# A change to a kernel

A Trainium2 kernel in raw Bass for eight cores. Each change is traced through the code before it is run; then its result is given, and at the end why.

## The inputs

From the reference program:

~~~python
kernel_name = 'mk_vit_tower_postln_d2_tok_img1024_r4_f86a9c'
~~~

The reference program's inputs, by name, type and shape, before any split over the cores:

~~~text
x: float32 [32, 3, 96, 96]
L0_tok_W: float32 [256, 768]
L0_tok_b: float32 [256]
L0_tok_cls_token: float32 [1, 1, 256]
L0_tok_pos_embedding: float32 [1, 37, 256]
L0_attn_q_heads: float32 [256, 256]
L0_attn_k_heads: float32 [256, 256]
L0_attn_v_heads: float32 [256, 256]
L0_attn_output_proj: float32 [256, 256]
L0_ffn_Wr: float32 [8, 256]
L0_ffn_We: float32 [8, 256, 256]
L1_attn_w_q: float32 [16, 64, 256]
L1_attn_w_k: float32 [16, 64, 256]
L1_attn_w_v: float32 [16, 64, 256]
L1_attn_w_o: float32 [1024, 256]
L1_ffn_w_gate: float32 [1024, 256]
L1_ffn_w_up: float32 [1024, 256]
L1_ffn_w_down: float32 [256, 1024]
~~~

## The kernel

This version passes the check below. Parts that the changes do not touch are left out, as marked.

~~~python
from contextlib import ExitStack
import numpy as np
import concourse.bass as bass
from concourse import mybir
F32 = mybir.dt.float32
F32R = mybir.dt.float32r
BF16 = mybir.dt.bfloat16
U32 = mybir.dt.uint32
ALU = mybir.AluOpType
ACT = mybir.ActivationFunctionType
AX = mybir.AxisListType
B, SIDE, PATCH, CH = 32, 96, 16, 3
CORES, PAIRS = 8, 2
PER_SIDE = SIDE // PATCH
S = PER_SIDE * PER_SIDE + 1
IMG = B // CORES // PAIRS
IMAGES = PAIRS * IMG
SLOT = 64
GT = SLOT * (IMG - 1) + S
T = IMAGES * S
TS = IMAGES * SLOT
D = 256
PD = CH * PATCH * PATCH
KP = PD // 128
KD = D // 128
# ... lines 26 to 31 left out
E = 8
CAP = int(S * 2 / E * 1.5) + 1
FF = 1024
KF = FF // 128
# ... lines 36 to 39 left out
WARM_NOPS = 60
WARM_Q = 4
WARM_NORM = 6
WARM_YS = 3
# ... lines 44 to 50 stand in the diff
PLACES = 32
TAKEN = 100.0
CHUNKS = (2, 2, 1, 1)
CHUNK_AT = tuple(sum(CHUNKS[:i]) for i in range(len(CHUNKS) + 1))
# ... lines 55 to 57 left out
C_PLACE = C_IOTA + E
C_WR = C_PLACE + CAP
C_ALL = C_WR + KD * E
X_CLS = KD * S
X_TOKB = X_CLS + KD
X_HALF = X_TOKB + KD
# ... lines 64 to 72 stand in the diff
    ("qk1", 6, 0), ("qk1", 7, 1), ("s1", 1, 2, 3), ("pt1", 0, 6, 7), ("v1", 2, 4), ("v1", 3, 5), ("ot1", 0, 0, 1),
    ("pt1", 1, 2, 3), ("wsum", 2, 4), ("y1t", 0, 6), ("y1t", 1, 7), ("ot1", 1, 4, 5), ("y1", 0, 6), ("y1", 1, 7),
    ("xqt", 0, 0), ("gu", 0, 1), ("gu", 1, 2), ("gu", 2, 3), ("gu", 3, 4), ("xqt", 1, 5),
    ("gu", 4, 0), ("gu", 6, 7), ("gu", 5, 1), ("gu", 7, 2), ("hqt", 0, 3), ("hqt", 1, 4), ("down", 0, 1), ("hqt", 2, 5), ("hqt", 3, 0),
    ("down", 1, 7))
BANKS_OF = {f[0:2]: f[2:] for f in FILLINGS}
KINDS = list(dict.fromkeys(f[0] for f in FILLINGS))
def vit_tower(nc, consts, xw, qk0w, v0w, o0w, we, qk1w, v1w, o1w, wg, wu, wd, out):
    ctx = ExitStack()
    with ctx:
        def sb(name, shape, dt=F32):
            return ctx.enter_context(nc.sbuf_tensor(name, shape, dt))
        def of_pairs(name, shape, dt=F32):
            return [sb(f"{name}_{g}", shape, dt) for g in range(PAIRS)]
        def sem(name):
            return ctx.enter_context(nc.semaphore(name))
        cst = sb("cst", [128, C_ALL])
        ident = cst[:, 0:128]
        mask_f = cst[0:GT, C_MASK:C_MASK + S]
        before_f = cst[0:GT, C_BEFORE:C_BEFORE + GT]
        iota = cst[0:GT, C_IOTA:C_IOTA + E]
        place_of = cst[0:GT, C_PLACE:C_PLACE + CAP]
        wr_t = cst[:, C_WR:C_WR + KD * E].rearrange("p (k e) -> p k e", k=KD)
# ... lines 96 to 98 left out
        ones = sb("ones", [128, 128])
# ... lines 100 to 124 left out
        we_raw = sb("we_raw", [128, KD * E * D])
        we_t = we_raw[:, :].rearrange("p (u k n) -> p u k n", u=E // 2, k=KD)
# ... lines 127 to 140 left out
        q0, k0_of = sb("q0", [128, KD, T]), sb("k0_of", [128, 2, KD, T])
        v0 = sb("v0", [128, IMAGES, HP, 2 * (D0 + 1)])
        p = [sb(f"p_{b}", [GT, 16, SLOT]) for b in range(2)]
        pt = sb("pt", [GT, 16, 2 * SLOT])
        nmax = [sb(f"nmax_{b}", [GT, 2, 8]) for b in range(2)]
        psums = [sb(f"psums_{b}", [GT, 16]) for b in range(2)]
        pshare = [sb(f"pshare_{b}", [GT, 16]) for b in range(2)]
        rsum = of_pairs("rsum", [GT, H])
# ... lines 149 to 155 stand in the diff
        xs = sb("xs", [128, PAIRS, KD, E, PLACES])
        ys = of_pairs("ys", [128, 2, D])
        top = sb("top", [GT, PAIRS, 8])
        top_at = sb("top_at", [GT, PAIRS, 8], U32)
        top_atf = sb("top_atf", [GT, PAIRS, 2])
        onehot = sb("onehot", [GT, PAIRS, 2, E])
        chosen = sb("chosen", [GT, PAIRS, E], BF16)
        gap = sb("gap", [GT, PAIRS])
        egap = sb("egap", [GT, PAIRS])
        esum = sb("esum", [GT, PAIRS])
        share = sb("share", [GT, PAIRS])
        gate1 = sb("gate1", [GT, PAIRS, E])
        gate2 = sb("gate2", [GT, PAIRS, E])
        gates = sb("gates", [GT, PAIRS, E])
        h3 = of_pairs("h3", [GT, D])
        h2 = of_pairs("h2", [GT, D])
        h2t = sb("h2t", [128, KD, TS])
        h2t_hi = of_pairs("h2t_hi", [128, KD, GT], F32R)
        h2t_lo = of_pairs("h2t_lo", [128, KD, GT], F32R)
        y1t = sb("y1t", [128, KD, IMAGES * SLOT])
        o1t = sb("o1t", [128, KO, IMAGES * SLOT])
        lack = of_pairs("lack", [GT, D])
        nh3 = of_pairs("nh3", [GT, D])
        cmax = of_pairs("cmax", [GT, 1])
        cmax127 = of_pairs("cmax127", [GT, 1])
        xstep = of_pairs("xstep", [GT, 1])
        xscale = of_pairs("xscale", [GT, 1])
        xstep2 = of_pairs("xstep2", [GT, 1])
        hstep = of_pairs("hstep", [GT, 1])
        hstep127 = of_pairs("hstep127", [GT, 1])
        hleast = of_pairs("hleast", [GT, 1])
        xqt = of_pairs("xqt", [128, KD, GT], BF16)
# ... lines 188 to 194 left out
        hmax = of_pairs("hmax", [GT, 1])
        hsize = of_pairs("hsize", [GT, 1])
        hscale = of_pairs("hscale", [GT, 1])
        ystep = of_pairs("ystep", [GT, 1])
        xgu = of_pairs("xgu", [GT, 1])
        yunit = of_pairs("yunit", [GT, 1])
        hqt = of_pairs("hqt", [128, KF, GT], BF16)
        res = of_pairs("res", [128, D])
        stats = of_pairs("stats", [GT, 4, 6])
        mv = of_pairs("mv", [GT, 4, 2])
        var_eps = of_pairs("var_eps", [GT, 4])
        rstd = of_pairs("rstd", [GT, 4])
# ... lines 207 to 213 stand in the diff
        v1w_hi_ready, v1w_lo_ready = sem("v1w_hi_ready"), sem("v1w_lo_ready")
        whole_h2t, h2t_ready = sem("whole_h2t"), sem("h2t_ready")
        o1t_ready = sem("o1t_ready")
        nmax_ready, p_exp = [sem("nmax0_ready"), sem("nmax1_ready")], [sem("p0_exp"), sem("p1_exp")]
# ... lines 218 to 223 left out
        ones_ready, ones_b_ready = sem("ones_ready"), sem("ones_b_ready")
# ... lines 225 to 227 left out
        winv_ready, gu_sq_ready, gu_size_ready = sem("winv_ready"), sem("gu_sq_ready"), sem("gu_size_ready")
        wround, wclip, wq_ready = sem("wround"), sem("wclip"), sem("wq_ready")
        rsum_ready = sem("rsum_ready")
        ln_stats = sem("ln_stats")
# ... lines 232 to 237 stand in the diff
        esum_ready, share_ready = sem("esum_ready"), sem("share_ready")
        gate1_ready, gate2_ready = sem("gate1_ready"), sem("gate2_ready")
        cmax_ready, cmax127_ready, xstep_ready, xscale_ready = sem("cmax_ready"), sem("cmax127_ready"), sem("xstep_ready"), sem("xscale_ready")
        hstep127_ready, hleast_ready = sem("hstep127_ready"), sem("hleast_ready")
# ... lines 242 to 249 left out
        def bank_of(kind, n=0):
            return banks[BANKS_OF[kind, n][0]]
        def half_banks(kind, n):
            b = BANKS_OF[kind, n][0]
# ... lines 254 to 256 left out
        def drained_when(kind, n):
            if kind == "k0":
                return drained[kind], 2
            if kind in ("v0", "xs"):
                return drained[kind], 2
            if kind == "ye":
# ... lines 263 to 268 stand in the diff
                return h2_ready, n + 1
            if kind == "gu":
                return (relu_ready, hid_ready)[n % 2], n // 2 + 1
            if kind == "wsum":
                return wmean_ready, n + 1
            if kind == "ot1":
                return o1t_ready, 2 * n + 2
            return drained[kind], n + 1
        claimed = []
        holders = {i: [] for i in range(8)}
        def claim(pe, kind, n=0):
            want = FILLINGS[len(claimed)]
            assert want[0:2] == (kind, n), f"{kind} {n} out of order"
            claimed.append((kind, n))
            for held in dict.fromkeys(h for i in want[2:] for h in holders[i]):
                if held[0] in ("pt0", "pt1"):
                    pe.wait_ge(pt_even[int(held[0][2])], held[1] + 1)
                    pe.wait_ge(pt_odd[int(held[0][2])], held[1] + 1)
                else:
                    pe.wait_ge(*drained_when(*held))
            for i in want[2:]:
                holders[i] = [(kind, n)]
            return bank_of(kind, n)
# ... lines 292 to 300 left out
        def rows(ps, n, width=GT):
            return ps[:, 0:n * width].rearrange("p (k t) -> p k t", k=n)
# ... lines 303 to 312 left out
        def ot1_ps(b, a):
            return psum[:, BANKS_OF["ot1", b][a], 0:4 * PAIRS * S].rearrange("p (k g s) -> p k g s", k=4, s=S)
# ... lines 315 to 318 left out
        def _(sp):
            for i in range(len(CHUNKS)):
                c = slice(i and X_AT + CHUNK_AT[i] * (T + D), X_AT + CHUNK_AT[i + 1] * (T + D))
                sp.dma_start(space_xw[:, c], blocks(xw, 128 * c.start, c.stop - c.start)).then_inc(w_in[f"xw{i}"], 16)
            for i, kind in ((1, "k0"), (0, "q0")):
                c = slice(i * D, (i + 1) * D)
                sp.dma_start(qk0w_t[:, :, c], blocks(qk0w, 128 * KD * D * i, KD * D).rearrange("p (k n) -> p k n", k=KD)).then_inc(w_in[kind], 16)
            sp.dma_start(cst[:, :], consts).then_inc(w_in["const"], 16)
            sp.dma_start(v0w_t, v0w).then_inc(w_in["v0"], 16)
            sp.dma_start(o0w_t, o0w).then_inc(w_in["o0"], 16)
            sp.dma_start(v1w_raw, v1w).then_inc(w_in["v1"], 16)
            for j in range(4):
                c = slice(1024 * j, 1024 * j + 1024)
                sp.dma_start(we_raw[:, c], we[:, c]).then_inc(w_in[f"we{j}"], 16)
            sp.dma_start(ff_raw[0][:, :], wg).then_inc(w_in["gate"], 16)
            sp.dma_start(qk1w_t[:, :, 0:W1], qk1w[:, :, 0:W1]).then_inc(w_in["qk1a"], 16)
            sp.dma_start(ff_raw[1][:, :], wu).then_inc(w_in["up"], 16)
            sp.dma_start(qk1w_t[:, :, W1:], qk1w[:, :, W1:]).then_inc(w_in["qk1b"], 16)
            sp.dma_start(ff_raw[2][:, :], wd).then_inc(w_in["down"], 16)
            sp.dma_start(o1w_raw, o1w).then_inc(w_in["o1"], 16)
# ... lines 339 to 343 left out
        def _(pe):
            def mm(o, l, r, first=True, last=True):
                return nc.tensor.matmul(o, l, r, start=first, stop=last)
# ... lines 347 to 350 left out
            def flip(ps, src, blocks, size=128, id_=None, step=GT):
                for i in range(blocks):
                    last = nc.tensor.transpose(ps[0:size, i * step:i * step + GT], src[:, i * size:(i + 1) * size],
                                               (ident if id_ is None else id_)[0:GT, 0:GT])
                return last
            def keep_warm(n, bank):
                for _ in range(n):
                    mm(bank[:, :].rearrange("p (r n) -> p r n", r=4), ones_b[:, :], ones_b[:, :].unsqueeze(1).to_broadcast([128, 4, 128]))
# ... lines 359 to 363 left out
            def embed():
                ps = [claim(pe, "tok", m) for m in range(KD)]
                for i in range(len(CHUNKS)):
                    pe.wait_ge(w_in[f"xw{i}"], 16)
                    for m in range(KD):
                        for k in range(CHUNK_AT[i], CHUNK_AT[i + 1]):
                            last = mm(ps[m][:, 0:T], tokw_t[:, k, m * 128:(m + 1) * 128], x_in[:, k, :], k == 0, k == KP - 1)
                            if k == KP - 1:
                                last.then_inc(full["tok"], 1)
            def project0(kind, at):
                ps = claim(pe, kind)
                pe.wait_ge(w_in[kind], 16)
                for k in range(KD):
                    pe.wait_ge(drained["tok"], k + 1)
# ... lines 378 to 381 left out
                last.then_inc(full[kind], 1)
            def values0():
                ps = claim(pe, "v0")
                pe.wait_ge(w_in["v0"], 16)
# ... lines 386 to 391 left out
                last.then_inc(full["v0"], 1)
            def tile_of(kind, b, z, a, x, n):
                return psum[side(a), BANKS_OF[kind, b][z], x * S:(x + n) * S].rearrange("p (x s) -> p x s", s=S)
            def masks(layer, b):
                kind = f"s{layer}"
                claim(pe, kind, b)
                ps = half_banks(kind, b)
                for z in range(2):
                    mm(ps[:, z], ident_b[0:GT, 0:GT], mask_b[:, :].unsqueeze(1).to_broadcast([GT, 4 * PAIRS, S]), True, False)
            def scores0(b):
                if b == 0:
                    pe.wait_ge(drained["q0"], 1)
                    pe.wait_ge(drained["k0"], 2)
                for i in range(IMAGES):
                    for z in range(2):
                        r = slice(64 * b + 32 * z, 64 * b + 32 * z + 32)
                        for t in range(KD):
                            last = mm(tile_of("s0", b, z, t, 2 * i, 2), q0[r, t, image(0, i)], k0_of[r, :, t, image(0, i)], False, i == IMAGES - 1)
                last.then_inc(full["s0"], 1)
            def scores1(b):
                pe.wait_ge(drained["qk1"], 4 * b + 4)
                for n in range(IMAGES):
                    for i in range(4):
                        for z in range(2):
                            r = slice(64 * z, 64 * z + 64)
                            q, k = q1[r, 4 * b + i, image(0, n)], k1[r, 4 * b + i, image(0, n)]
                            last = mm(tile_of("s1", b, z, i % 2, i // 2 * IMAGES + n, 1), q, k.unsqueeze(1), False, n == IMAGES - 1 and i > 1)
                last.then_inc(full["s1"], 1)
            def p_flip(layer, b):
                kind = f"pt{layer}"
                claim(pe, kind, b)
# ... lines 423 to 427 left out
                for m in range(8):
                    last = nc.tensor.transpose(banks[BANKS_OF[kind, b][m // 4]][0:GT, m % 4 * GT:(m % 4 + 1) * GT], pairs_of[:, m, 0:GT],
                                               ident[0:GT, 0:GT])
                last.then_inc(full[kind], 1)
            def mix0(b, g):
                if b == 0:
                    claim(pe, "o0", g)
                ps = bank_of("o0", g)
                pe.wait_ge(drained["v0"], 2)
# ... lines 437 to 441 left out
                for n in range(4 * b, 4 * b + 4):
                    j, t = n // 2, n % 2
                    for a in range(IMG):
                        i = IMG * g + a
                        last = mm(ps[side(a, SLOT), n * w:(n + 1) * w], pt[:, 4 * j + i, side(t, SLOT)], v0[0:GT, i, n, :])
                if b == 1:
                    last.then_inc(full["o0"], 1)
            def out0_flip(g):
                ps = claim(pe, "t0", g)
                pe.wait_ge(drained["o0"], g + 1)
                flip(ps, o0[g], KD).then_inc(full["t0"], 1)
            def residual0(g):
                ps = claim(pe, "y0", g)
                for k in range(KD):
                    mm(ps[0:GT, k * 128:(k + 1) * 128], h0t[:, k, tokens(g)], ident, k == 0, False)
            def out0(g):
                pe.wait_ge(w_in["o0"], 16)
                pe.wait_ge(drained["t0"], g + 1)
# ... lines 460 to 480 stand in the diff
                pe.wait_ge(chosen_ready, 1)
                mm(ps[0:GT, 0:PAIRS * E], before_b[:, :], chosen[:, :, :].rearrange("p g e -> p (g e)")).then_inc(full["place"], 1)
# ... lines 483 to 488 stand in the diff
                            c = (KD * g + k) * SLOTS
                            last = mm(psum[:, BANKS_OF["xs", 0][a], c:c + SLOTS], h1[g][side(a), k * 128:(k + 1) * 128], slot_of[side(a), g, :, :])
                last.then_inc(full["xs"], 1)
            def spread_flip(g):
                ps = claim(pe, "gt", g)
                pe.wait_ge(spread_ready, IMG)
                flip(ps, spread[:, g, :, :].rearrange("p e x -> p (e x)"), 2).then_inc(full["gt"], 1)
            def experts(g, u):
                ps = claim(pe, "ye", g) if u == 0 else bank_of("ye", g)
                if g == 0:
                    pe.wait_ge(drained["xs"], 2)
                for k in range(KD):
                    for z in range(4):
                        e = 4 * u + z
                        if g == 0:
                            pe.wait_ge(w_in[f"we{e // 2}"], 16)
                        last = mm(ps[PLACES * z:PLACES * z + PLACES, u * D:(u + 1) * D], xs[:, g, k, e, :],
                                  we_t[:, e // 2, k, e % 2 * D:(e % 2 + 1) * D], k == 0, k == KD - 1)
                if u == 1:
                    last.then_inc(full["ye"], 1)
            def combine(g):
                pe.wait_ge(drained["gt"], g + 1)
                pe.wait_ge(ys_ready[g], 1)
                for u in range(2):
                    last = mm(bank_of("acc", g)[0:GT, 0:D], spread_t[g][:, u, :], ys[g][:, u, :], False, u == 1)
                last.then_inc(full["acc"], 1)
            def h2_flip(g):
                ps = claim(pe, "h2t", g)
                pe.wait_ge(h2_ready, g + 1)
                flip(ps, h2[g], KD).then_inc(full["h2t"], 1)
            def values1(g, u):
                ps = claim(pe, "v1", 2 * g + u)
# ... lines 521 to 528 left out
            def project1(f):
                ps = claim(pe, "qk1", f)
                pe.wait_ge(w_in["qk1a" if f < 4 else "qk1b"], 16)
                if f == 0:
                    pe.wait_ge(whole_h2t, PAIRS)
                for m in range(2):
                    for k in range(KD):
                        c = (2 * f + m) * 128
                        last = mm(ps[:, m * T:(m + 1) * T].rearrange("p (i s) -> p i s", s=S), qk1w_t[:, k, c:c + 128],
                                  packed(h2t[:, k, :]), k == 0, k == KD - 1)
                last.then_inc(full["qk1"], 1)
            def mix1(b):
                claim(pe, "ot1", b)
                pe.wait_ge(pt_even[1], b + 1)
                pe.wait_ge(pt_odd[1], b + 1)
                for g in range(PAIRS):
                    pe.wait_ge(drained["v1"], 2 * g + b + 1)
                    for i in range(4):
                        for z in range(2):
                            for a in range(IMG):
# ... lines 549 to 551 left out
                                last = mm(psum[64 * y:64 * y + 64, BANKS_OF["ot1", b][a], c:c + S], v1[g][side(a), D1 * h:D1 * h + D1],
                                          pt[side(a), 8 * b + PAIRS * k + g, side(y)])
                last.then_inc(full["ot1"], 1)
            def out1(m, start, stop):
                if start == 0:
                    claim(pe, "y1t", m)
                    pe.wait_ge(w_in["o1"], 16)
                pe.wait_ge(o1t_ready, 2 * (start // 4) + 2)
                ps = bank_of("y1t", m)[:, 0:T].rearrange("p (i s) -> p i s", s=S)
                for k in range(start, stop):
                    last = mm(ps, o1w_t[:, k, m * 128:(m + 1) * 128], packed(o1t[:, k, :]), k == 0, k == KO - 1)
                if stop == KO:
                    last.then_inc(full["y1t"], 1)
            def y1_flip(g):
                ps = claim(pe, "y1", g)
                pe.wait_ge(drained["y1t"], KD)
                for m in range(KD):
                    last = nc.tensor.transpose(ps[0:GT, m * 128:(m + 1) * 128], y1t[:, m, tokens(g)], ident)
                last.then_inc(full["y1"], 1)
            def xr_flip(g):
                ps = claim(pe, "xqt", g)
                if g == 0:
                    keep_warm(WARM_FFN, ps)
                pe.wait_ge(xr_ready, g + 1)
                flip(ps, xr[g], KD).then_inc(full["xqt"], 1)
            def gate_up(g, u):
                ps = claim(pe, "gu", 4 * g + u)
# ... lines 579 to 582 left out
                for k in range(KD):
                    last = mm(ps[0:GT, :], xqt[g][:, k, :], w[:, k, (u // 2) * 512:(u // 2) * 512 + 512], k == 0, k == KD - 1)
                last.then_inc(full["gu"], 1)
            def hidr_flip(g, u):
                ps = claim(pe, "hqt", 2 * g + u)
# ... lines 588 to 591 left out
                flip(ps, hidr[g][:, 512 * u:512 * u + 512], 4).then_inc(full["hqt"], 1)
            def down(g):
                ps = claim(pe, "down", g)
                pe.wait_ge(wq_ready, 3)
                for k in range(KF):
                    if k % 4 == 0:
                        pe.wait_ge(*drained_when("hqt", 2 * g + k // 4))
                    last = mm(ps[0:GT, 0:D], hqt[g][:, k, :], down_q[:, k, :], k == 0, k == KF - 1)
                last.then_inc(full["down"], 1)
            def sum_sizes(i):
                ps = claim(pe, "wsum", i)
                pe.wait_ge(ones_ready, 1)
                pe.wait_ge(wabs_ready, 2 * i + 2)
                for half in range(2):
                    last = mm(ps[:, 0:1], ones[:, :], wabs[:, 2 * i + half:2 * i + half + 1], half == 0, half == 1)
                last.then_inc(full["wsum"], 1)
# ... lines 608 to 610 left out
            keep_warm(WARM_Q, banks[7])
            project0("k0", D)
            project0("q0", 0)
            pe.wait_ge(tables_ready, 7)
            masks(0, 0)
            masks(0, 1)
# ... lines 617 to 622 stand in the diff
            mix0(0, 1)
            mix0(1, 0)
            mix0(1, 1)
            residual0(0)
            out0_flip(0)
            residual0(1)
# ... lines 629 to 641 stand in the diff
            spread_flip(0)
            spread_flip(1)
            experts(1, 0)
            combine(0)
            experts(1, 1)
            keep_warm(WARM_YS, bank_of("gt"))
# ... lines 648 to 650 left out
            keep_warm(WARM_HT, bank_of("gt", 1))
# ... lines 652 to 682 left out
            keep_warm(8, banks[6])
            hidr_flip(0, 0)
            keep_warm(2, banks[6])
            hidr_flip(0, 1)
            keep_warm(2, banks[6])
# ... lines 688 to 692 left out
        def _(act):
            def copy(o, i, scale=1.0):
                return nc.scalar.activation(o, i, ACT.Copy, scale=scale)
            def keep_q0():
                act.wait_ge(full["q0"], 1)
                copy(q0[:, :, :], rows(bank_of("q0"), KD, T), D0 ** -0.5).then_inc(drained["q0"], 1)
            def keep_v0(t):
                act.wait_ge(full["v0"], 1)
                act.wait_ge(v0_ones, 1)
                r = side(t, SLOT)
                copy(v0[r, :, :, t * (D0 + 1):t * (D0 + 1) + D0],
                     bank_of("v0")[r, :].rearrange("p (i h d) -> p i h d", i=IMAGES, h=HP)).then_inc(drained["v0"], 1)
            def exponentials(layer, b):
                act.wait_ge(drained[f"s{layer}"], b + 1)
                nc.scalar.activation(p[b][:, :, 0:S], p[b][:, :, 0:S], ACT.Exp).then_inc(p_exp[layer], 1)
            def keep_pt(layer, b):
                act.wait_ge(full[f"pt{layer}"], b + 1)
                copy(pt_of(b, 0), pt_ps(layer, b, 0)).then_inc(pt_even[layer], 1)
# ... lines 711 to 719 stand in the diff
                copy(xs_of(0), xs_ps(0)).then_inc(drained["xs"], 1)
            def keep_spread(g):
                act.wait_ge(full["gt"], g + 1)
                copy(spread_t[g][:, :, :], rows(bank_of("gt", g), 2)).then_inc(drained["gt"], 1)
            def keep_ys(g):
                act.wait_ge(full["ye"], g + 1)
                copy(ys[g][:, :, :], bank_of("ye", g).rearrange("p (u d) -> p u d", u=2)).then_inc(ys_ready[g], 1)
            def keep_h2t(g):
                act.wait_ge(full["h2t"], g + 1)
                ps = rows(bank_of("h2t", g), KD)
                copy(h2t[:, :, tokens(g)], ps).then_inc(whole_h2t, 1)
                copy(h2t_hi[g][:, :, :], ps).then_inc(drained["h2t"], 1)
            def keep_qk1(f):
                act.wait_ge(full["qk1"], f + 1)
                b = f // 2
                copy((q1, k1)[f % 2][:, 2 * b:2 * b + 2, :], rows(bank_of("qk1", f), 2, T),
                     D1 ** -0.5 if f % 2 == 0 else 1.0).then_inc(drained["qk1"], 1)
            def keep_v1(g, u):
                act.wait_ge(full["v1"], 2 * g + u + 1)
                ps = bank_of("v1", 2 * g + u)
                copy(v1[g][:, 512 * u:512 * u + 512], ps[0:GT, :]).then_inc(drained["v1"], 1)
            def keep_o1t(b):
                act.wait_ge(full["ot1"], b + 1)
                act.wait_ge(rest_ready, 4)
                copy(o1t_of(b, 0), ot1_ps(b, 0)).then_inc(o1t_ready, 1)
            def v1w_high(j):
                act.wait_ge(w_in["v1"], 16)
                c = slice(1024 * j, 1024 * j + 1024)
# ... lines 748 to 754 stand in the diff
                nc.scalar.activation(wq[:, i, c], ff_raw[i][:, c], ACT.Abs,
                                     accum_out=wabs[:, 2 * i + half:2 * i + half + 1]).then_inc(wabs_ready, 1)
            def ternary_round(i, half):
                act.wait_ge(winv_ready, i + 1)
                x = ff_raw[i][:, 1024 * half:1024 * half + 1024]
                nc.scalar.activation(x, x, ACT.Identity, scale=winv[:, i:i + 1], bias=magic_t[:, :]).then_inc(wround, 1)
            def relu_gate(g, half):
                act.wait_ge(full["gu"], 4 * g + GU_ORDER[g].index(2 * half) + 1)
                nc.scalar.activation(relu[g][:, half, :], bank_of("gu", 4 * g + 2 * half)[0:GT, :], ACT.Relu).then_inc(relu_ready, 1)
# ... lines 764 to 766 left out
            def round_h(g, half):
# ... lines 768 to 770 left out
                nc.scalar.activation(hidr[g][:, c], hid[g][:, half, :], ACT.Identity, scale=hscale[g][:, :],
                                     bias=magic_t[0:GT, :]).then_inc(hidr_ready, 1)
            def lack_of(g):
                act.wait_ge(ln_var, 4 + g + 1)
                nc.scalar.activation(lack[g][:, :], bank_of("y1", g)[0:GT, 0:D], ACT.Identity, scale=-1.0,
                                     bias=mv[g][:, 2, 0:1]).then_inc(drained["y1"], 1)
            def scale_lack(g):
                act.wait_ge(drained["y1"], g + 1)
                act.wait_ge(ln_rstd, 4 + g + 1)
                copy(nh3[g][:, :], lack[g][:, :], rstd[g][:, 2:3]).then_inc(nh3_ready, 1)
            def keep_h3(g):
                act.wait_ge(nh3_ready, g + 1)
                copy(h3[g][:, :], nh3[g][:, :], -1.0).then_inc(h3_ready, 1)
            def keep_hqt(g, u):
                act.wait_ge(full["hqt"], 2 * g + u + 1)
                nc.scalar.activation(hqt[g][:, 4 * u:4 * u + 4, :], rows(bank_of("hqt", 2 * g + u), 4), ACT.Identity,
                                     bias=nmagic_t[:, :]).then_inc(hqt_ready, 1)
            act.wait_ge(ones_ready, 1)
            nc.scalar.activation(spare[:, :], ones[:, 0:1], ACT.Exp)
            act.wait_ge(tables_ready, 7)
            keep_q0()
            exponentials(0, 0)
            keep_v0(0)
            exponentials(0, 1)
            keep_pt(0, 0)
# ... lines 796 to 805 stand in the diff
            keep_ys(0)
            keep_spread(0)
            keep_spread(1)
            size_sum(0, 1)
# ... lines 810 to 861 left out
        def _(dve):
            def keep_h0t():
                for k in range(KD):
                    dve.wait_ge(full["tok"], k + 1)
                    nc.vector.tensor_tensor(packed(h0t[:, k, :]), bank_of("tok", k)[:, 0:T].rearrange("p (i s) -> p i s", s=S),
                                            pos_t[:, k:k + 1, :].to_broadcast([128, IMAGES, S]), ALU.add).then_inc(drained["tok"], 1)
            def keep_k0_of(par):
                dve.wait_ge(full["k0"], 1)
                nc.vector.tensor_scalar(k0_of[:, par, :, :], rows(bank_of("k0"), KD, T), half_of[:, par:par + 1], None,
                                        ALU.mult).then_inc(drained["k0"], 1)
            def keep_v0(t):
                dve.wait_ge(full["v0"], 1)
                r = side(t, SLOT)
                nc.vector.tensor_copy(v0[r, :, :, t * (D0 + 1):t * (D0 + 1) + D0],
                                      bank_of("v0")[r, :].rearrange("p (i h d) -> p i h d", i=IMAGES, h=HP)).then_inc(drained["v0"], 1)
            def row_max(layer, b):
# ... lines 878 to 880 left out
                nc.vector.tensor_tensor(score_rows(b), half_banks(f"s{layer}", b),
                                        nmax[b][:, :, :].unsqueeze(3).to_broadcast([GT, 2, 8, S]), ALU.add).then_inc(drained[f"s{layer}"], 1)
# ... lines 883 to 885 left out
            def share_rows(b):
                dve.wait_ge(p_exp[1], b + 1)
                nc.vector.tensor_reduce(psums[b][:, :], p[b][:, :, 0:S], AX.X, ALU.add).then_inc(psums_ready, 1)
# ... lines 889 to 891 left out
                nc.vector.tensor_tensor(p[b][:, :, 0:S], p[b][:, :, 0:S], pshare[b][:, :].unsqueeze(2).to_broadcast([GT, 16, S]),
                                        ALU.mult).then_inc(p_shared, 1)
            def normalise0(g):
                dve.wait_ge(full["o0"], g + 1)
                ps = bank_of("o0", g)[0:GT, 0:H * (D0 + 1)].rearrange("p (h d) -> p h d", h=H)
                nc.vector.reciprocal(rsum[g][:, :], ps[:, :, D0]).then_inc(rsum_ready, 1)
                dve.wait_ge(rsum_ready, g + 1)
                nc.vector.tensor_tensor(o0[g][:, :].rearrange("p (h d) -> p h d", h=H), ps[:, :, 0:D0],
                                        rsum[g][:, :].unsqueeze(2).to_broadcast([GT, H, D0]), ALU.mult).then_inc(drained["o0"], 1)
            def variance(g, i, src):
                nc.vector.bn_stats(stats[g][:, i, :], src).then_inc(ln_stats, 1)
                dve.wait_ge(ln_stats, 2 * i + g + 1)
                dve.nop(nofuse=True)
                nc.vector.bn_aggr(mv[g][:, i, :], stats[g][:, i, :]).then_inc(ln_var, 1)
                shifted(g, i)
            def shifted(g, i):
                dve.wait_ge(ln_var, 2 * i + g + 1)
                dve.nop(nofuse=True)
                nc.vector.tensor_scalar(var_eps[g][:, i:i + 1], mv[g][:, i, 1:2], EPS, None, ALU.add).then_inc(ln_shift, 1)
            def standardise(g, i, dst, src):
                dve.wait_ge(ln_var, 2 * i + g + 1)
                dve.wait_ge(ln_rstd, 2 * i + g + 1)
                return nc.vector.tensor_scalar(dst, src, mv[g][:, i, 0:1], rstd[g][:, i:i + 1], ALU.subtract, ALU.mult)
            def norm0_front(g):
# ... lines 916 to 922 stand in the diff
            def h2t_low(g):
                dve.wait_ge(drained["h2t"], g + 1)
                nc.vector.tensor_tensor(h2t_lo[g][:, :, :], h2t[:, :, tokens(g)], h2t_hi[g][:, :, :].bitcast(F32),
                                        ALU.subtract).then_inc(h2t_ready, 1)
# ... lines 927 to 930 left out
            def keep_o1t(b):
                dve.wait_ge(full["ot1"], b + 1)
                nc.vector.tensor_copy(o1t_of(b, 1), ot1_ps(b, 1)).then_inc(o1t_ready, 1)
            def choose_top(g):
                dve.wait_ge(full["logit"], g + 1)
                dve.nop(nofuse=True)
                nc.vector.max(top[:, g, :], bank_of("logit", g)[0:GT, 0:E]).then_inc(top_ready, 1)
            def choose_places(g):
                dve.wait_ge(top_ready, g + 1)
                dve.nop(nofuse=True)
                nc.vector.max_index(top_at[:, g, :], top[:, g, :], bank_of("logit", g)[0:GT, 0:E]).then_inc(drained["logit"], 1)
            def choose_rows():
                nc.vector.tensor_tensor(gap[:, :], top[:, :, 1], top[:, :, 0], ALU.subtract).then_inc(gap_ready, 1)
                dve.wait_ge(drained["logit"], PAIRS)
                nc.vector.tensor_copy(top_atf[:, :, :], top_at[:, :, 0:2]).then_inc(atf_ready, 1)
                dve.wait_ge(atf_ready, 1)
                nc.vector.tensor_tensor(onehot[:, :, :, :], iota.unsqueeze(1).unsqueeze(1).to_broadcast([GT, PAIRS, 2, E]),
                                        top_atf[:, :, :].unsqueeze(3).to_broadcast([GT, PAIRS, 2, E]), ALU.is_equal).then_inc(onehot_ready, 1)
                dve.wait_ge(onehot_ready, 1)
                nc.vector.tensor_tensor(chosen[:, :, :], onehot[:, :, 0, :], onehot[:, :, 1, :], ALU.add).then_inc(chosen_ready, 1)
# ... lines 951 to 957 stand in the diff
                nc.vector.reciprocal(share[:, :], esum[:, :]).then_inc(share_ready, 1)
                dve.wait_ge(gate1_ready, 1)
                nc.vector.tensor_tensor(gate2[:, :, :], gate1[:, :, :], onehot[:, :, 0, :], ALU.add).then_inc(gate1_ready, 1)
                dve.wait_ge(share_ready, 1)
                dve.wait_ge(gate1_ready, 2)
                nc.vector.tensor_tensor(gates[:, :, :], gate2[:, :, :], over_experts(share), ALU.mult).then_inc(gate2_ready, 1)
            def slots():
                dve.wait_ge(full["place"], 1)
                place = bank_of("place")[0:GT, 0:PAIRS * E].rearrange("p (g e) -> p g e", g=PAIRS)
                nc.vector.tensor_tensor(slot_of[:, :, :, :], place.unsqueeze(3).to_broadcast([GT, PAIRS, E, CAP]),
                                        place_of.unsqueeze(1).unsqueeze(1).to_broadcast([GT, PAIRS, E, CAP]), ALU.is_equal).then_inc(drained["place"], 1)
            def spread_gates():
                dve.wait_ge(gate2_ready, 1)
                dve.wait_ge(drained["place"], 1)
                dve.wait_ge(rest_ready, 1)
                for a in range(IMG):
                    nc.vector.tensor_tensor(spread[side(a), :, :, CAP * a:CAP * a + CAP], slot_of[side(a), :, :, :],
                                            gates[side(a), :, :].unsqueeze(3).to_broadcast([S, PAIRS, E, CAP]), ALU.mult).then_inc(spread_ready, 1)
            def norm1_front(g):
                dve.wait_ge(full["acc"], g + 1)
                variance(g, 1, bank_of("acc", g)[0:GT, 0:D])
            def norm1_back(g):
                standardise(g, 1, h2[g][:, :], bank_of("acc", g)[0:GT, 0:D]).then_inc(h2_ready, 1)
            def keep_y1t(m):
# ... lines 982 to 984 left out
                nc.vector.tensor_tensor(packed(y1t[:, m, :]), bank_of("y1t", m)[:, 0:T].rearrange("p (i s) -> p i s", s=S),
                                        packed(h2t[:, m, :]), ALU.add).then_inc(drained["y1t"], 1)
            def norm2_stats(g):
                dve.wait_ge(full["y1"], g + 1)
                nc.vector.bn_stats(stats[g][:, 2, :], bank_of("y1", g)[0:GT, 0:D]).then_inc(ln_stats, 1)
            def norm2_var(g):
                dve.wait_ge(ln_stats, 4 + g + 1)
                dve.nop(nofuse=True)
                nc.vector.bn_aggr(mv[g][:, 2, :], stats[g][:, 2, :]).then_inc(ln_var, 1)
                shifted(g, 2)
            def norm2_size(g):
# ... lines 996 to 998 left out
                nc.vector.tensor_scalar(cmax127[g][:, :], cmax[g][:, :], -1.0 / 127.0, None, ALU.mult).then_inc(cmax127_ready, 1)
            def norm2_back(g):
                dve.wait_ge(ln_rstd, 4 + g + 1)
                dve.wait_ge(cmax127_ready, g + 1)
                nc.vector.tensor_scalar(xstep[g][:, :], cmax127[g][:, :], rstd[g][:, 2:3], -EPS / 127.0, ALU.mult, ALU.min).then_inc(xstep_ready, 1)
                dve.wait_ge(xstep_ready, g + 1)
                nc.vector.reciprocal(xscale[g][:, :], xstep[g][:, :]).then_inc(xscale_ready, 1)
            def round_x(g):
                dve.wait_ge(xscale_ready, g + 1)
                dve.wait_ge(nh3_ready, g + 1)
                nc.vector.tensor_scalar(xr[g], nh3[g][:, :], xscale[g][:, :], ROUND, ALU.mult, ALU.add).then_inc(xr_ready, 1)
            def keep_xqt(g):
                dve.wait_ge(full["xqt"], g + 1)
                nc.vector.tensor_scalar(xqt[g][:, :, :], rows(bank_of("xqt", g), KD), ROUND, 127.0, ALU.subtract, ALU.min).then_inc(drained["xqt"], 1)
            def hidden(g, half):
                dve.wait_ge(full["gu"], 4 * g + GU_ORDER[g].index(2 * half + 1) + 1)
                dve.wait_ge(relu2_ready, 2 * g + half + 1)
                nc.vector.tensor_tensor(hid[g][:, half, :], relu[g][:, half, :], bank_of("gu", 4 * g + 2 * half + 1)[0:GT, :], ALU.mult).then_inc(hid_ready, 1)
# ... lines 1017 to 1020 left out
            def h_scale(g):
                dve.wait_ge(hmax_ready, g + 1)
                dve.wait_ge(hleast_ready, g + 1)
                nc.vector.tensor_scalar(hsize[g][:, :], hmax[g][:, :], 1.0 / 127.0, hleast[g][:, :], ALU.mult, ALU.max).then_inc(hsize_ready, 1)
                dve.wait_ge(hsize_ready, g + 1)
                nc.vector.reciprocal(hscale[g][:, :], hsize[g][:, :]).then_inc(hscale_ready, 1)
            def round_h(g, half):
                dve.wait_ge(hscale_ready, g + 1)
                c = slice(half * 512, half * 512 + 512)
                nc.vector.tensor_scalar(hidr[g][:, c], hid[g][:, half, :], hscale[g][:, :], ROUND, ALU.mult, ALU.add).then_inc(hidr_ready_v, 1)
            def keep_hqt(g, u):
                dve.wait_ge(full["hqt"], 2 * g + u + 1)
                nc.vector.tensor_scalar(hqt[g][:, 4 * u:4 * u + 4, :], rows(bank_of("hqt", 2 * g + u), 4), ROUND, 127.0,
                                        ALU.subtract, ALU.min).then_inc(hqt_ready_v, 1)
            def norm3_sum(g):
# ... lines 1036 to 1038 left out
                nc.vector.scalar_tensor_tensor(z2[g], bank_of("down", g)[0:GT, 0:D], ystep[g][:, :], h3[g][:, :],
                                               ALU.mult, ALU.add).then_inc(drained["down"], 1)
# ... lines 1041 to 1043 left out
            def norm3_var(g):
                dve.wait_ge(ln_stats, 6 + g + 1)
                dve.nop(nofuse=True)
                nc.vector.bn_aggr(mv[g][:, 3, :], stats[g][:, 3, :]).then_inc(ln_var, 1)
                shifted(g, 3)
            def norm3_back(g):
                standardise(g, 3, res[g][0:GT, :], z2[g]).then_inc(out_ready, 1)
            def ternary_mean(i):
                dve.wait_ge(full["wsum"], i + 1)
                nc.vector.tensor_scalar(wmean[:, i:i + 1], bank_of("wsum", i)[:, 0:1], 1.0 / (D * FF), EPS, ALU.mult, ALU.max).then_inc(wmean_ready, 1)
# ... lines 1054 to 1056 left out
            def gu_sizes():
                dve.wait_ge(wmean_ready, 2)
                nc.vector.tensor_tensor(gu_sq[:, :], wmean[:, 0:1], wmean[:, 0:1], ALU.mult).then_inc(gu_sq_ready, 1)
                dve.wait_ge(gu_sq_ready, 1)
                nc.vector.tensor_scalar(gu_size[:, :], gu_sq[:, :], wmean[:, 1:2], -1.0, ALU.mult, ALU.mult).then_inc(gu_size_ready, 1)
# ... lines 1062 to 1073 left out
            for t in range(KD):
                c = t * (D0 + 1) + D0
                nc.vector.memset(v0[side(t), :, :, c:c + 1], 1.0).then_inc(v0_ones, 1)
            dve.wait_ge(w_in["xw0"], 16)
            for k in range(KD):
                nc.vector.tensor_scalar(pos_t[:, k, 1:S], pos_t[:, k, 1:S], tokb_t[:, k:k + 1], None, ALU.add).then_inc(pos_ready, 1)
                nc.vector.tensor_scalar(pos_t[:, k, 0:1], pos_t[:, k, 0:1], cls_t[:, k:k + 1], None, ALU.add).then_inc(pos_ready, 1)
            dve.wait_ge(pos_ready, 2 * KD)
            keep_h0t()
            dve.wait_ge(w_in["const"], 16)
            nc.vector.tensor_copy(ident_b[:, :], ident).then_inc(tables_ready, 1)
# ... lines 1085 to 1089 left out
            row_max(0, 0)
            row_max(0, 1)
            keep_pt(0, 0)
            keep_v0(1)
# ... lines 1094 to 1099 stand in the diff
            norm0_back(1)
            choose_top(0)
            choose_places(0)
            choose_top(1)
            choose_places(1)
            choose_rows()
            slots()
            gate_sums()
            keep_xs()
            spread_gates()
            v1w_low(0)
# ... lines 1111 to 1168 left out
        def _(pool):
            def deviation(g, i):
                pool.wait_ge(ln_shift, 2 * i + g + 1)
                pool.nop(nofuse=True)
                nc.gpsimd.tensor_tensor(rstd[g][:, i:i + 1], var_eps[g][:, i:i + 1], mhalf[0:GT, :], ALU.pow).then_inc(ln_rstd, 1)
            def h_steps(g):
# ... lines 1175 to 1183 left out
                nc.gpsimd.tensor_scalar(hstep127[g][:, :], hstep[g][:, :], 127.0 / EPS, None, ALU.mult).then_inc(hstep127_ready, 1)
# ... lines 1185 to 1187 left out
            def y_step(g):
                pool.wait_ge(hsize_ready, g + 1)
                pool.wait_ge(yunit_ready, g + 1)
                nc.gpsimd.tensor_tensor(ystep[g][:, :], hsize[g][:, :], yunit[g][:, :], ALU.mult).then_inc(ystep_ready, 1)
            nc.gpsimd.memset(ones[:, :], 1.0).then_inc(ones_ready, 1)
            nc.gpsimd.memset(h0t[:, :, :].rearrange("p k (i s) -> p (k i) s", s=SLOT)[:, :, S:SLOT], 0.0).then_inc(gaps_ready, 1)
            nc.gpsimd.memset(v0[:, :, :, :], 0.0).then_inc(v0_ones, 1)
# ... lines 1195 to 1219 left out
def kernel(**inputs):
# ... lines 1221 to 1223 left out
    def rows(w, k):
        return np.ascontiguousarray(w.reshape(k, 128, -1).transpose(1, 0, 2))
# ... lines 1226 to 1285 left out
~~~

## The check

Each version is built for the chip and then run in the instruction-level simulator with its race detector on. The run must end, and the outputs must be finite and agree with the reference within bounds. A version can fail by a data race, a semaphore race, a deadlock, NaN or inf, wrong values, a read of memory that it has not written, or a refusal by the build. The simulator fills memory that was never written with NaN and refuses most reads of bytes that still belong to an earlier tile.

## Change 1, to the kernel above

~~~diff
--- before.py
+++ after.py
@@ -44,7 +44,7 @@
 WARM_HT = 2
 WARM_FFN = 11
 WARM_ROUTE = 3
-WARM_FLIP = 2
+WARM_FLIP = (0, 2)
 HP = H // 2
 SLOTS = E * CAP
 ROWS = IMG * CAP
@@ -64,9 +64,9 @@
 X_AT = X_HALF + 2
 GU_ORDER = ((0, 1, 2, 3), (0, 2, 1, 3))
 FILLINGS = (
-    ("tok", 0, 0), ("tok", 1, 1), ("k0", 0, 3), ("q0", 0, 2), ("s0", 0, 4, 5), ("s0", 1, 6, 7), ("v0", 0, 0),
+    ("tok", 0, 0), ("tok", 1, 1), ("k0", 0, 3), ("q0", 0, 2), ("s0", 0, 4, 5), ("s0", 1, 6, 7), ("v0", 0, 0), ("wr", 0, 1),
     ("pt0", 0, 2, 3), ("pt0", 1, 4, 5), ("o0", 0, 7), ("o0", 1, 0), ("y0", 0, 1), ("t0", 0, 2), ("y0", 1, 6), ("t0", 1, 3),
-    ("h1t", 0, 4), ("h1t", 1, 5), ("logit", 0, 7), ("logit", 1, 0), ("acc", 0, 2), ("acc", 1, 3), ("place", 0, 1),
+    ("y0t", 0, 4), ("y0t", 1, 5), ("logit", 0, 7), ("logit", 1, 0), ("acc", 0, 2), ("place", 0, 1), ("acc", 1, 3),
     ("xs", 0, 4, 5), ("ye", 0, 6), ("gt", 0, 0), ("gt", 1, 1), ("ye", 1, 7),
     ("h2t", 0, 6), ("wsum", 0, 4), ("v1", 0, 7), ("h2t", 1, 5), ("v1", 1, 0),
     ("qk1", 0, 4), ("qk1", 1, 1), ("qk1", 2, 2), ("qk1", 3, 3), ("s1", 0, 6, 7), ("wsum", 1, 0), ("qk1", 4, 5), ("qk1", 5, 4),
@@ -149,7 +149,10 @@
         o0 = of_pairs("o0", [GT, D])
         o0t = of_pairs("o0t", [128, KD, GT])
         h1 = of_pairs("h1", [GT, D])
-        h1t = of_pairs("h1t", [128, KD, GT])
+        y0 = of_pairs("y0", [GT, D])
+        y0t = of_pairs("y0t", [128, KD, GT])
+        wr_even = sb("wr_even", [128, KD, E])
+        nshift = of_pairs("nshift", [GT, 1])
         slot_of = sb("slot_of", [GT, PAIRS, E, CAP])
         spread = sb("spread", [GT, PAIRS, E, PLACES])
         spread_t = of_pairs("spread_t", [128, 2, GT])
@@ -207,7 +210,7 @@
         psum = ctx.enter_context(nc.psum_tensor("psum", [128, 8, 512], F32))
         banks = [psum[:, i, :] for i in range(8)]
         full = {k: sem("full_" + k) for k in KINDS}
-        drained = {k: sem("drained_" + k) for k in KINDS if k not in ("y0", "gu", "wsum", "acc", "ot1", "pt0", "pt1", "ye", "hqt")}
+        drained = {k: sem("drained_" + k) for k in KINDS if k not in ("y0", "gu", "wsum", "acc", "ot1", "pt0", "pt1", "ye", "hqt", "wr")}
         gaps_ready, rest_ready = sem("gaps_ready"), sem("rest_ready")
         w_in = {k: sem("in_" + k) for k in
                 ["xw0", "xw1", "xw2", "xw3", "const", "q0", "k0", "v0", "o0", "we0", "we1", "we2", "we3", "qk1a", "qk1b", "v1", "o1", "gate", "up", "down"]}
@@ -232,6 +235,7 @@
         ln_var = sem("ln_var")
         ln_shift = sem("ln_shift")
         ln_rstd = sem("ln_rstd")
+        wr_ready, y0_ready, nshift_ready = sem("wr_ready"), sem("y0_ready"), sem("nshift_ready")
         h1_ready, h2_ready, h3_ready, out_ready = sem("h1_ready"), sem("h2_ready"), sem("h3_ready"), sem("out_ready")
         top_ready, atf_ready = sem("top_ready"), sem("atf_ready")
         onehot_ready, chosen_ready, gap_ready, egap_ready = sem("onehot_ready"), sem("chosen_ready"), sem("gap_ready"), sem("egap_ready")
@@ -263,6 +267,8 @@
                 return ys_ready[n], 1
             if kind == "hqt":
                 return (hqt_ready_v, 1) if n == 3 else (hqt_ready, n + 1)
+            if kind == "wr":
+                return wr_ready, KD
             if kind == "y0":
                 return h1_ready, n + 1
             if kind == "acc":
@@ -460,21 +466,29 @@
                 for k in range(KD):
                     last = mm(bank_of("y0", g)[0:GT, 0:D], o0t[g][:, k, :], o0w_t[:, k, :], False, k == KD - 1)
                 last.then_inc(full["y0"], 1)
-            def h1_flip(g):
-                ps = claim(pe, "h1t", g)
-                keep_warm((WARM_NORM, WARM_FLIP)[g], ps)
-                pe.wait_ge(h1_ready, g + 1)
-                flip(ps, h1[g], KD).then_inc(full["h1t"], 1)
+            def sum_wr():
+                ps = claim(pe, "wr")
+                pe.wait_ge(w_in["const"], 16)
+                pe.wait_ge(ones_ready, 1)
+                for k in range(KD):
+                    last = mm(ps[:, 0:E], ones[:, :], wr_t[:, k, :], k == 0, k == KD - 1)
+                last.then_inc(full["wr"], 1)
+            def y0_flip(g):
+                ps = claim(pe, "y0t", g)
+                keep_warm(WARM_FLIP[g], ps)
+                pe.wait_ge(y0_ready, g + 1)
+                flip(ps, y0[g], KD).then_inc(full["y0t"], 1)
             def route(g):
                 ps = claim(pe, "logit", g)
-                pe.wait_ge(drained["h1t"], g + 1)
+                pe.wait_ge(drained["y0t"], g + 1)
+                pe.wait_ge(wr_ready, KD)
                 for k in range(KD):
-                    last = mm(ps[0:GT, 0:E], h1t[g][:, k, :], wr_t[:, k, :], k == 0, k == KD - 1)
+                    last = mm(ps[0:GT, 0:E], y0t[g][:, k, :], wr_even[:, k, :], k == 0, k == KD - 1)
                 last.then_inc(full["logit"], 1)
             def residual_moe(g):
                 ps = claim(pe, "acc", g)
-                for k in range(KD):
-                    mm(ps[0:GT, k * 128:(k + 1) * 128], h1t[g][:, k, :], ident, k == 0, False)
+                pe.wait_ge(h1_ready, g + 1)
+                mm(ps[0:GT, 0:D], ident[0:GT, 0:GT], h1[g][:, :], True, False)
             def places():
                 ps = claim(pe, "place")
                 keep_warm(WARM_ROUTE, ps)
@@ -483,6 +497,7 @@
             def dispatch():
                 claim(pe, "xs")
                 pe.wait_ge(drained["place"], 1)
+                pe.wait_ge(h1_ready, PAIRS)
                 for g in range(PAIRS):
                     for k in range(KD):
                         for a in range(IMG):
@@ -617,6 +632,7 @@
             scores0(0)
             scores0(1)
             values0()
+            sum_wr()
             p_flip(0, 0)
             p_flip(0, 1)
             mix0(0, 0)
@@ -629,13 +645,13 @@
             out0_flip(1)
             out0(0)
             out0(1)
-            h1_flip(0)
-            h1_flip(1)
+            y0_flip(0)
+            y0_flip(1)
             route(0)
             route(1)
             residual_moe(0)
+            places()
             residual_moe(1)
-            places()
             dispatch()
             experts(0, 0)
             experts(0, 1)
@@ -711,9 +727,16 @@
             def keep_o0t(g):
                 act.wait_ge(full["t0"], g + 1)
                 copy(o0t[g][:, :, :], rows(bank_of("t0", g), KD)).then_inc(drained["t0"], 1)
-            def keep_h1t(g):
-                act.wait_ge(full["h1t"], g + 1)
-                copy(h1t[g][:, :, :], rows(bank_of("h1t", g), KD)).then_inc(drained["h1t"], 1)
+            def keep_y0(g):
+                act.wait_ge(full["y0"], g + 1)
+                copy(y0[g][:, :], bank_of("y0", g)[0:GT, 0:D]).then_inc(y0_ready, 1)
+            def keep_y0t(g):
+                act.wait_ge(full["y0t"], g + 1)
+                copy(y0t[g][:, :, :], rows(bank_of("y0t", g), KD)).then_inc(drained["y0t"], 1)
+            def keep_h1(g):
+                act.wait_ge(nshift_ready, g + 1)
+                nc.scalar.activation(h1[g][:, :], bank_of("y0", g)[0:GT, 0:D], ACT.Identity, scale=rstd[g][:, 0:1],
+                                     bias=nshift[g][:, :]).then_inc(h1_ready, 1)
             def keep_xs():
                 act.wait_ge(full["xs"], 1)
                 act.wait_ge(rest_ready, 2)
@@ -748,7 +771,9 @@
                 copy(v1w_part[0][:, c], v1w_raw[:, c]).then_inc(v1w_hi_ready, 1)
             def gap_exp():
                 act.wait_ge(gap_ready, 1)
-                nc.scalar.activation(egap[:, :], gap[:, :], ACT.Exp).then_inc(egap_ready, 1)
+                for g in range(PAIRS):
+                    act.wait_ge(ln_rstd, g + 1)
+                    nc.scalar.activation(egap[:, g:g + 1], gap[:, g:g + 1], ACT.Exp, scale=rstd[g][:, 0:1]).then_inc(egap_ready, 1)
             def size_sum(i, half):
                 act.wait_ge(w_in[("gate", "up", "down")[i]], 16)
                 c = slice(1024 * half, 1024 * half + 1024)
@@ -796,10 +821,14 @@
             keep_pt(0, 1)
             keep_o0t(0)
             keep_o0t(1)
+            keep_y0(0)
+            keep_y0(1)
+            keep_y0t(0)
+            keep_y0t(1)
+            keep_h1(0)
+            keep_h1(1)
+            gap_exp()
             v1w_high(0)
-            keep_h1t(0)
-            keep_h1t(1)
-            gap_exp()
             v1w_high(1)
             keep_xs()
             size_sum(0, 0)
@@ -916,7 +945,13 @@
                 dve.wait_ge(full["y0"], g + 1)
                 variance(g, 0, bank_of("y0", g)[0:GT, 0:D])
             def norm0_back(g):
-                standardise(g, 0, h1[g][:, :], bank_of("y0", g)[0:GT, 0:D]).then_inc(h1_ready, 1)
+                dve.wait_ge(ln_rstd, g + 1)
+                nc.vector.tensor_scalar(nshift[g][:, :], mv[g][:, 0, 0:1], rstd[g][:, 0:1], -1.0, ALU.mult, ALU.mult).then_inc(nshift_ready, 1)
+            def centre_wr():
+                dve.wait_ge(full["wr"], 1)
+                for k in range(KD):
+                    nc.vector.scalar_tensor_tensor(wr_even[:, k, :], bank_of("wr")[:, 0:E], -1.0 / D, wr_t[:, k, :],
+                                                   ALU.mult, ALU.add).then_inc(wr_ready, 1)
             def keep_xs():
                 dve.wait_ge(full["xs"], 1)
                 nc.vector.tensor_copy(xs_of(1), xs_ps(1)).then_inc(drained["xs"], 1)
@@ -951,7 +986,7 @@
             def gate_sums():
                 def over_experts(x):
                     return x[:, :].unsqueeze(2).to_broadcast([GT, PAIRS, E])
-                dve.wait_ge(egap_ready, 1)
+                dve.wait_ge(egap_ready, PAIRS)
                 nc.vector.tensor_scalar(esum[:, :], egap[:, :], 1.0, None, ALU.add).then_inc(esum_ready, 1)
                 nc.vector.tensor_tensor(gate1[:, :, :], onehot[:, :, 1, :], over_experts(egap), ALU.mult).then_inc(gate1_ready, 1)
                 dve.wait_ge(esum_ready, 1)
@@ -1094,6 +1129,7 @@
             keep_pt(0, 1)
             normalise0(0)
             normalise0(1)
+            centre_wr()
             norm0_front(0)
             norm0_front(1)
             norm0_back(0)
~~~

### Trace

1. The hunks, in order:
- `WARM_FLIP` becomes `(0, 2)`.
- `FILLINGS` gains `("wr", 0, 1)` after v0, renames h1t to y0t (banks 4, 5), and puts place (bank 1) between acc 0 and acc 1.
- SBUF loses `h1t` and gains `y0`, `y0t`, `wr_even` and `nshift`.
- `drained` leaves out `wr`. `wr_ready`, `y0_ready` and `nshift_ready` are new. `drained_when("wr")` is `wr_ready, KD`.
- PE gains `sum_wr` and `y0_flip`. `route` multiplies `y0t` by `wr_even`. `residual_moe` adds h1 through ident. `dispatch` waits on `h1_ready`.
- PE call order gains `sum_wr()` and moves `places()`.
- ACT gains `keep_y0`, `keep_y0t` and `keep_h1`. `gap_exp` scales per pair. The ACT order changes.
- DVE `norm0_back` now makes `nshift`. `centre_wr` is new. `gate_sums` waits for `PAIRS`, and `centre_wr()` follows `normalise0(1)`.

2. Does the claim order still meet the assertion? PE calls masks(0,0), masks(0,1), scores, `values0`, `sum_wr`, then `p_flip`. The list has s0 0, s0 1, v0, wr, pt0 0. Later come y0t 0, y0t 1, logit 0, logit 1, acc 0, place, acc 1, xs, matching `y0_flip` twice, `route` twice, `residual_moe(0)`, `places`, `residual_moe(1)`, `dispatch`. The assertion holds.

3. Do the bank hand-overs wait for the right thing?
- Bank 1: wr waits `drained["tok"] >= 2`. y0 0 waits `wr_ready >= 2`. place waits `h1_ready >= 1`. gt 1 waits for `drained["place"]`.
- Bank 6: y0 1 is followed by ye 0, waiting `h1_ready >= 2`.
- Banks 4 and 5: y0t waits for pt0's two semaphores at 2, and xs waits `drained["y0t"]` at 1 and 2.
- Banks 2 and 3: acc follows t0 through `drained["t0"]`.

Each later PE write follows the last listed reader.

4. Can y0's claim on `wr_ready` deadlock? PE reaches `residual0(0)` after all four `mix0` calls. DVE reaches `centre_wr` after `normalise0(0)` and `normalise0(1)`, which need `full["o0"]` 1 and 2. `mix0(1, 0)` and `mix0(1, 1)` raise those before the claim. `sum_wr` itself needs only the constants and `ones_ready`. No cycle here.

5. Could the new ACT order close a cycle? `keep_y0(0)` and `keep_y0(1)` need `out0(0)` and `out0(1)`, which need `drained["t0"]` from the earlier `keep_o0t`. `y0_flip` then gets `y0_ready` 1 and 2, and `keep_y0t` gives `drained["y0t"]`. `keep_h1` needs `nshift`, which needs `ln_rstd` from Pool and `ln_shift` from DVE. `residual_moe(0)` waits `h1_ready` 1 after both routes are issued. `gap_exp` needs `gap_ready`, coming from DVE after the logits. `places` needs `chosen_ready`, which does not need `egap`. The chain runs forward.

6. Is the new arithmetic equivalent? GT is 64 + 37 = 101, D is 256, KD is 2. `ones` as lhsT gives every partition the column sums of wr over 256 rows, and -1/256 times that plus wr centres each column. Then y0 @ wr_even equals (y0 - mean) @ wr. The positive rstd does not change the order of the top two, and `scale=rstd[g][:, 0:1]` restores the gap before Exp. `nshift` is -mean*rstd, so Identity with scale rstd gives the standardised h1. The 101-row identity matmul gives [101, 256] in the same layout as before. Exact ties aside, values agree.

7. Are the new operands written first and legal? `scalar_tensor_tensor` has one PSUM tensor and one SBUF tensor. `wr_t` comes with the const DMA, and DVE has waited for it before `ident_b`. `nshift` reads `mv` after the ln_var wait in `shifted` and `rstd` after `ln_rstd`. `gap_exp` writes two columns of `egap` and increments twice, and `gate_sums` waits for 2. `route` waits `wr_ready >= 2`; both increments come from DVE in order. `dispatch` and `residual_moe` have their own `h1_ready` waits. Space changes by about 2 KiB a partition; no total can be formed.

8. What orders the readers of the y0 bank? Pair 0's y0 is bank 1 and pair 1's is bank 6. There are now three reads. ACT has `act.wait_ge(full["y0"], g + 1)` then `copy(y0[g][:, :], bank_of("y0", g)[0:GT, 0:D])`. DVE has `dve.wait_ge(full["y0"], g + 1)` then `variance(g, 0, bank_of("y0", g)[0:GT, 0:D])`, whose first instruction is `bn_stats` on that bank. `keep_h1` reads later.

9. `keep_h1` waits `nshift_ready`, which follows `bn_stats` through `ln_stats`, `ln_var`, `ln_shift` and `ln_rstd`, so that read is ordered after the DVE one. `keep_y0` has no such wait: nothing between it and `bn_stats` names `y0_ready` or `ln_stats` on either side.

10. Can the two meet in time? At g = 0 PE's `out0(0)` brings `full["y0"]` to 1. ACT has finished `keep_o0t(1)`, which `out0(1)` rather than `out0(0)` needs, and DVE has finished `normalise0(1)` and `centre_wr`. `centre_wr` must precede `residual0(0)`, so DVE is waiting at `norm0_front(0)` by then. ACT soon starts a 256-column read of bank 1, partitions 0 to 100. DVE reads the same 256 columns of the same quadrants. At g = 1 the same pair recurs on bank 6 with `full["y0"]` at 2.

11. Is read against read harmless? The Trainium skill's PSUM page says two different engines on one bank and 32-partition quadrant at once raise a collision, ScalarE read with VectorE read included, and colliding reads mostly return wrong data. Other printed pairs stay apart: `keep_v0` splits at partition 64, `keep_o1t` reads separate banks, and `lack_of` waits `ln_var` behind `norm2_stats`. The y0 pair has neither separation nor wait.

12. Weighing: claims, hand-overs, chain and arithmetic close. What stays open is the ACT copy against DVE `bn_stats` on banks 1 and 6, released by one semaphore value. No write is involved, so the forecast depends on the check holding read pairs to the bank rule. A PSUM bank conflict is the expected first failure, with some real chance that it goes unreported.

Verdict before the run: it fails with a data race (chance of passing: 45 in 100).

### Result

The version failed with a data race.

~~~text
PsumBankConflict: PSUM bank conflict (core 0): Activation READ(psum) and the earlier DVE READ(psum) both use PSUM bank 1, partitions 0-31, and nothing orders them: the earlier instruction is DVE instruction #33 and engine Activation is only synchronized with DVE instructions through #32.
Prior Instruction I-1167 : DVE BNStats wait:S[full_y0]>=1 out=[dt.float32@stats_0_set:[[24, 101], [1, 6]]] in=[dt.float32@psum_set+512:[[4096, 101], [1, 256]]]  update:S[ln_stats]++1
[cut]
~~~

## Trying a fix

Steps 8 to 11 found this. The Activation read is `keep_y0(0)`; DVE instruction #33 is its `BNStats` of bank 1, released by `full_y0` and raising `ln_stats`. Pair 1 repeats it on bank 6. `keep_y0(g)` must wait for `ln_stats` at `g + 1`.

~~~diff
--- before.py
+++ after.py
@@ -730,4 +730,5 @@
             def keep_y0(g):
                 act.wait_ge(full["y0"], g + 1)
+                act.wait_ge(ln_stats, g + 1)
                 copy(y0[g][:, :], bank_of("y0", g)[0:GT, 0:D]).then_inc(y0_ready, 1)
             def keep_y0t(g):
~~~

`norm0_front(0)` and `norm0_front(1)` raise `ln_stats` to 1 and 2, so each ACT copy follows the DVE read of its bank. DVE raises both counts in order and needs only `full["y0"]`, which `keep_o0t` already makes possible, so no cycle forms. `keep_h1` reads later on ACT. The remaining risk is a second fault hidden behind this one, in left-out lines or in the values of the new routing arithmetic; it looks small. Chance of passing: 88 in 100.

The patched version passed the check.

The pass confirms that the wait orders both pairs' reads and closes no cycle; the version was not run on a chip. It cures the fault and keeps the whole change, giving up the overlap of the ACT copy with `bn_stats`. `norm0_front` could have waited for `y0_ready` instead. The forecast's "needs only `full["y0"]`" is too narrow: between the two counts DVE also waits for its own `ln_stats` and `ln_var`.

## Why change 1 failed

The deciding rule, on the Trainium skill's PSUM page, is that two engines need an order per bank and 32-partition quadrant, reads included. Before the change DVE alone read this bank while it held y0, for the statistics and again in `standardise`, so its own queue kept the reads apart. A chip would be harmed where the two reads overlap: that page measures an error status and mostly wrong data for ScalarE read with VectorE read.

The trace in hindsight. The forecast was right. Steps 8 to 11 decided it. Step 10 has one false clause: "ACT has finished `keep_o0t(1)`" when `full["y0"]` reaches 1. `out0(0)` waits for `drained["t0"]` only at 1, so only `keep_o0t(0)` is guaranteed by then; the race stands, since `keep_y0(0)` simply follows `keep_o0t(1)` in ACT's order. Step 4 says that `sum_wr` needs only the constants and `ones_ready`, but its claim of bank 1 also waits for `drained["tok"]` at 2, as step 3 says; that wait closes no cycle. The first result settles step 12's doubt: the check does report read against read. The recurrence on bank 6 is not shown by the printed message. Step 5 rested on left-out lines for the Pool calls of `deviation`, and step 2 on some unprinted PE calls. The patched version's pass bears out the chain and the arithmetic of steps 5 and 6 as far as the check tests them.

To carry over. When a change adds a reader on another engine to a PSUM bank, check that a wait, direct or through a chain, orders it against every existing reader on a different engine in the same 32-partition quadrants, because sharing the producer's semaphore releases both together and read against read counts as a conflict.
